# A change to a kernel

A Trainium2 kernel in raw Bass. Each change is traced through the code before it is run; then its result is given, and at the end why.

## The inputs

From the reference program:

~~~python
kernel_name = 'mk_sandwich_d2_jaxref_r8_11ab31'
~~~

The reference program's inputs, by name, type and shape:

~~~text
L0_attn_resid: float32 [1, 1024, 512]
L0_attn_Wq: float32 [512, 512]
L0_attn_Wk: float32 [512, 128]
L0_attn_Wv: float32 [512, 128]
L0_attn_Wo: float32 [512, 512]
L0_ffn_qweight_gu: uint32 [64, 2752]
L0_ffn_qzeros_gu: uint32 [4, 344]
L0_ffn_scales_gu: float32 [4, 2752]
L0_ffn_g_idx_gu: int32 [512]
L0_ffn_qweight_down: uint32 [172, 512]
L0_ffn_qzeros_down: uint32 [10, 64]
L0_ffn_scales_down: float32 [10, 512]
L0_ffn_g_idx_down: int32 [1376]
L1_attn_w_q: float32 [512, 4096]
L1_attn_w_k: float32 [512, 1024]
L1_attn_w_v: float32 [512, 1024]
L1_attn_w_o: float32 [4096, 512]
L1_ffn_W_base: float32 [512, 512]
L1_ffn_b_base: float32 [512]
L1_ffn_W_router: float32 [8, 512]
L1_ffn_lora_A: float32 [8, 16, 512]
L1_ffn_lora_B: float32 [8, 512, 16]
~~~

## The kernel

This version passes the check below. Parts that the changes do not touch are left out, as marked.

~~~python
from contextlib import ExitStack, contextmanager
import concourse.bass as bass
import concourse.mybir as mybir
F32 = mybir.dt.float32
F32R = mybir.dt.float32r
I32 = mybir.dt.int32
U32 = mybir.dt.uint32
ALU = mybir.AluOpType
ACT = mybir.ActivationFunctionType
AX = mybir.AxisListType
P = 128
T = 1024
D = 512
KT = D // P
TB = T // P
HALF = 512
EPS = 1e-5
MASKED = 1e30
HEADS = 32
KV = 8
GH = HEADS // KV
DH0 = D // HEADS
# ... lines 23 to 32 left out
class Core:
    def __init__(self, nc, ctx):
        self.nc, self.own = nc, []
        self.banks = [ctx.enter_context(nc.psum_tensor(f"bank{i}", [P, HALF], F32)) for i in range(4)]
        self.slots = [ctx.enter_context(nc.psum_tensor(f"slot{i}", [P, 2 * HALF], F32)) for i in range(2)]
    def sem(self, name):
        handle = self.nc.alloc_semaphore(name=name)
        self.own.append(handle)
        return handle
    @contextmanager
    def stage(self, name):
        before, self.own = self.own, []
        with ExitStack() as ctx:
            yield lambda n, shape, dt=F32: ctx.enter_context(self.nc.sbuf_tensor(f"{name}_{n}", shape, dt))
# ... lines 47 to 200 stand in the diff
    def __init__(self, core, name, consts, x_src, x_dst, out, ready, tiles, turned_to=None, turn_banks=None, keep=None):
        self.ident, _, self.eps, _ = consts
        self.keep = keep
        self.src = x_src.rearrange("(b p) d -> b p d", p=P)
        self.dst = None if x_dst is None else x_dst.rearrange("(b p) d -> b p d", p=P)
        self.out, self.ready, self.turn_banks, self.turned_to = out, ready, turn_banks, turned_to
        self.x, self.y, self.xn, self.small = tiles
        small = lambda n, i: self.small[:, n * TB * 6 + i * TB:n * TB * 6 + (i + 1) * TB]
        self.stats = [self.small[:, 2 * TB * 6 + i * TB * 6:2 * TB * 6 + (i + 1) * TB * 6].rearrange("p (b s) -> p b s", s=6) for i in range(2)]
        self.mv = [self.small[:, i * TB * 6:i * TB * 6 + 2 * TB].rearrange("p (b s) -> p b s", s=2) for i in range(2)]
        self.std = [small(i, 2) for i in range(2)]
        self.rstd = [small(i, 3) for i in range(2)]
        self.shift = [small(i, 4) for i in range(2)]
        sem = lambda n: core.sem(f"{name}_{n}")
        self.x_loaded = [sem(f"x_loaded{i}") for i in range(self.RING)]
        self.stored = [sem(f"stored{i}") for i in range(self.RING)]
        self.summed = [sem(f"summed{i}") for i in range(2)]
        self.spread = [sem(f"spread{i}") for i in range(2)]
        self.rooted = [sem(f"rooted{i}") for i in range(2)]
        self.inverted = [sem(f"inverted{i}") for i in range(2)]
        self.shifted = [sem(f"shifted{i}") for i in range(2)]
        self.y_ready, self.x_ready, self.xn_ready = sem("y_ready"), sem("x_ready"), sem("xn_ready")
        self.turned, self.hi, self.lo = sem("turned"), sem("hi"), sem("lo")
# ... lines 224 to 227 left out
                sb("xn", [P, 2, D])[:, :, :], sb("small", [P, Seam.SMALL])[:, :])
# ... lines 229 to 243 left out
    def gpsimd(self, pool, b):
# ... lines 245 to 247 left out
        to = self.x[:, r, :] if self.keep is None else self.keep[:, b, :]
        pool.tensor_tensor(to, self.y[:, r, :], self.shift[0][:, b:b + 1].to_broadcast([P, D]),
                           ALU.add).then_inc(self.x_ready, 1)
    def root(self, act, i, b):
        act.wait_ge(self.spread[i], b + 1)
        act.activation(self.std[i][:, b:b + 1], self.mv[i][:, b, 1:2], ACT.Sqrt, bias=self.eps[:, 0:1]).then_inc(self.rooted[i], 1)
    def scalar(self, act, s):
        last = self.turned_to is None
# ... lines 256 to 260 left out
        if 0 <= b < TB:
# ... lines 262 to 264 left out
            act.activation(self.xn[:, b % 2, :], self.y[:, b % self.RING, :], ACT.Identity, scale=self.rstd[1][:, b:b + 1],
                           bias=self.shift[1][:, b:b + 1]).then_inc(self.xn_ready, 1)
# ... lines 267 to 273 left out
    def statistics(self, dve, i, b, x):
        dve.bn_stats(self.stats[i][:, b, :], x).then_inc(self.summed[i], 1)
        dve.wait_ge(self.summed[i], b + 1)
        dve.bn_aggr(self.mv[i][:, b, :], self.stats[i][:, b, :]).then_inc(self.spread[i], 1)
# ... lines 278 to 284 left out
    def vector(self, dve, s):
        last = self.turned_to is None
# ... lines 287 to 293 left out
        if not last and 0 <= b < TB:
            dve.wait_ge(self.hi, b + 1)
            cols = slice(b * P, (b + 1) * P)
            dve.tensor_tensor(self.turned_to[1][:, :, cols], self.turn_banks[b % 2][:, :].rearrange("p (k t) -> p k t", k=KT),
                              self.turned_to[0][:, :, cols].bitcast(F32), ALU.subtract).then_inc(self.lo, 1)
        if s < TB:
            r = s % self.RING
            self.inverse(dve, 0, s)
            dve.wait_ge(self.x_loaded[r], 16 * (s // self.RING + 1))
            if s >= self.RING:
                dve.wait_ge(self.x_ready, s - self.RING + 1)
                if not last:
                    dve.wait_ge(self.xn_ready, s - self.RING + 1)
            dve.wait_ge(self.inverted[0], s + 1)
            dve.scalar_tensor_tensor(self.y[:, r, :], self.out(s), self.rstd[0][:, s:s + 1], self.x[:, r, :],
                                     ALU.mult, ALU.add).then_inc(self.y_ready, 1)
# ... lines 310 to 313 left out
    def tensor(self, pe, b):
        pe.wait_ge(self.xn_ready, b + 1)
# ... lines 316 to 318 left out
            t = pe.transpose(self.turn_banks[b % 2][:, k * P:(k + 1) * P], self.xn[:, b % 2, k * P:(k + 1) * P], self.ident[:, :])
        t.then_inc(self.turned, 1)
def products(pe, out, pairs, start=True, stop=True):
    for n, (w, m) in enumerate(pairs):
        mm = pe.matmul(out, w, m, start=start and n == 0, stop=stop and n == len(pairs) - 1)
# ... lines 324 to 413 stand in the diff
                pool.wait_ge(v_set, 1)
# ... lines 415 to 464 stand in the diff
                     scr[part, g0 * DH0:g1 * DH0, :].rearrange("(g i) t -> i g t", i=DH0)).then_inc(sem, 16)
UNITS0 = [(g, h) for g in range(KV) for h in ((0, 1) if g < KV - 1 else (1, 0))]
RING0, PT0, LEAD0 = 3, 5, 3
def layer0_order():
# ... lines 469 to 471 left out
    done = {}
# ... lines 473 to 475 left out
        done[item] = start + cost + HOP
# ... lines 477 to 485 left out
    while c_todo:
# ... lines 487 to 503 left out
        ready, _, it = min((e for e in able if e[0] <= start + 30), key=lambda e: e[1])
# ... lines 505 to 558 left out
def score_banks():
    home, after, users, at = [], [], [None] * 4, 0
    for g, h in UNITS0:
        for n in range(4 * GH):
# ... lines 563 to 565 left out
            after.append(max((users[b] for b in mine if users[b] is not None), default=None))
            for b in mine:
                users[b] = len(home) - 1
            at = (at + h + 1) % 4
# ... lines 570 to 576 stand in the diff
    DIMS = 3 * DH0
    pe_order, act_order, dve_order, pool_order, ring = layer0_order()
    s_index = {it: n for n, it in enumerate(it for it in dve_order if it[0] == "S")}
    quad = {it[1:]: n for n, it in enumerate(it for it in pe_order if it[0] == "PV")}
# ... lines 581 to 583 left out
    def score_bank(n, c0, c1):
        bank = s_home[n][0]
        return core.slots[bank // 2][:, bank % 2 * HALF + c0:bank % 2 * HALF + c1]
    with core.stage("a0") as sb:
# ... lines 588 to 591 left out
        mm = [sb(f"mm{i}", [P, P]) for i in range(2)]
# ... lines 593 to 608 left out
        with nc.Block() as block:
# ... lines 610 to 634 left out
            def _(pool):
# ... lines 636 to 639 left out
                for it in pool_order:
# ... lines 641 to 647 left out
                    if it[0] == "P":
# ... lines 649 to 653 left out
                        parts = mm[u % 2][:, 0:8 * GH].rearrange("p (s j b) -> p s j b", s=2, b=4)
# ... lines 655 to 670 left out
            def _(act):
                for it in act_order:
# ... lines 673 to 685 left out
                    elif it[0] == "T":
# ... lines 687 to 690 left out
                        act.activation(pt[n % PT][:, j, 0:w], ring_bank(it)[:, 0:w], ACT.Exp, scale=-1.0).then_inc(ring_free, 1)
                    else:
                        if u >= 2:
                            act.wait_ge(norm_done, u - 1)
                        act.activation(ctxt[u % 2][:, :, :, :].rearrange("p b j i -> p (b j i)"), ring_bank(it)[:, :],
                                       ACT.Copy).then_inc(ring_free, 1)
            @block.vector
            def _(dve):
                for it in dve_order:
                    u = it[1]
                    if it[0] == "S":
                        qb, j = it[2], it[3]
                        n, w = s_index[it], (qb + 1) * P
                        if j == 0 and qb == 4 * UNITS0[u][1] and u > LEAD0:
                            dve.wait_ge(m_ready, u - LEAD0)
                        dve.wait_ge(max_full, n + 1)
                        dve.tensor_tensor_reduce(junk[:, s_home[n][0] * HALF:s_home[n][0] * HALF + w], score_bank(n, 0, w), mask[:, T - w:T], 1.0, 3e38,
                                                 ALU.add, ALU.min, low[u % (LEAD0 + 1)][:, j, qb % 4:qb % 4 + 1]).then_inc(max_free, 1)
                    else:
                        dve.wait_ge(ring_free, ring["C", u] + 1)
                        if u >= 2:
                            dve.wait_ge(norm_done, u - 1)
                        dve.reciprocal(rsum[u % 2][:, :, :], ctxt[u % 2][:, :, :, DH0]).then_inc(rec_done, 1)
            @block.tensor
            def _(pe):
                for it in pe_order:
                    u = it[1]
                    g, h = UNITS0[u]
# ... lines 719 to 724 stand in the diff
                            pe.wait_ge(max_free, s_after[n] + 1)
                        for c0 in range(0, w, HALF):
                            c1 = min(c0 + HALF, w)
                            t = pe.matmul(score_bank(n, c0, c1), q_stack[g % QBUFS][:, h, j, qb % 4 * P:(qb % 4 + 1) * P],
# ... lines 729 to 731 left out
                    if it[0] == "PV":
# ... lines 733 to 736 left out
                        pe.wait_ge(ring_free, ring["T", u, kb, GH - 1] + 1)
# ... lines 738 to 762 left out
def attention(core, name, layer, consts, acc, xh, xl, io):
    nc = core.nc
    ident, mask, eps, ones = consts
# ... lines 766 to 826 left out
    with core.stage(name) as sb:
# ... lines 828 to 833 left out
        AJ = 2 if one else 1
        at_h, at_l, wo_h, wo_l = (io[n] for n in ("at_h", "at_l", "wo_h", "wo_l"))
        ahead_loaded = core.sem(f"{name}_ahead_loaded")
# ... lines 837 to 843 left out
            vt = sb("vt", [P, T])
            wkvh, wkvl = sb("wkvh", [P, KT, 2 * P], F32R), sb("wkvl", [P, KT, 2 * P], F32R)
        else:
            DQ = 4 * DH0
            q_stack = sb("q_stack", [DQ, GH, T], F32R)
            k_stack = sb("k_stack", [DQ, KV, T], F32R)
            v_pad = sb("v_pad", [P, TB, GH, P], F32R)
            spread = sb("spread", [P, TB, 2, GH, DH0])
            scale_of = sb("scale_of", [P, 2, HALF])
            scaled = sb("scaled", [P, 2, HALF])
# ... lines 854 to 863 left out
        w_hi = core.sem(f"{name}_w_hi")
# ... lines 865 to 870 left out
        turned = core.sem(f"{name}_turned")
# ... lines 872 to 884 left out
        W_TURN = [w for u in W_AT for w in W_AT[u]]
        W_LAST = [w for w in W_TURN if w[0] == "wo" or w[0] == "q" and w[1] < GH]
        NW = len(W_TURN)
# ... lines 888 to 1338 left out
            "wh": sb("f0_wh", [P, 2, KT, 2, P], F32R), "wl": sb("f0_wl", [P, 2, KT, 2, P], F32R),
            "dh": sb("f0_dh", [P, 2, D], F32R), "dl": sb("f0_dl", [P, 2, D], F32R),
            "shift": sb("f0_shift", [P, 1], U32),
            "raw": sb("f0_raw", [P, 2, 3 * HALF], U32), "nibble": sb("f0_nibble", [P, 2, 3 * HALF], U32)}
# ... lines 1343 to 1350 left out
def finish_layer0(core, consts, xh, xl, ctxn, wo_h, wo_l, x_src, x_dst, tables, io, zeros_scr):
    nc = core.nc
    ident, mask, eps, ones = consts
    GROUPS, TILES = DN_GROUPS, KT + FT
    with core.stage("s1") as sb:
# ... lines 1356 to 1359 left out
        shift, raw, nibble = tables["shift"], tables["raw"], tables["nibble"]
# ... lines 1361 to 1363 left out
        HOT = 80
# ... lines 1365 to 1372 left out
        wh, wl, dh, dl = (tables[n] for n in ("wh", "wl", "dh", "dl"))
# ... lines 1374 to 1385 left out
        selected, diff_done, weight_done, w_hi, w_lo = (core.sem(f"s1_{n}") for n in ("selected", "diff_done", "weight_done", "w_hi", "w_lo"))
# ... lines 1387 to 1605 left out
        shift, raw, nibble = tables["shift"], tables["raw"], tables["nibble"]
        diff = sb("diff", [P, 2, HALF])
        weight = sb("weight", [P, 2, HALF])
        wh, wl, dh, dl = (tables[n] for n in ("wh", "wl", "dh", "dl"))
# ... lines 1610 to 1628 left out
        ahead_loaded = core.sem("f0_ahead_loaded")
# ... lines 1630 to 1642 left out
        def chunk(t, par, c, F):
            if c == 2:
                return t[0:F, par, 2 * HALF:3 * HALF]
            return t[:, par, c * HALF:(c + 1) * HALF].rearrange("p (k s n) -> p k s n", k=2, s=2)[:, :, :, 0:F]
# ... lines 1647 to 1652 left out
            def _(sp):
                def body(f, par, F, F_next):
                    if F_next:
                        sp.wait_ge(S["unpacked"], f + 1)
                        load_nibbles(sp, io, raw, 1 - par, f + 1, F_next, S[f"raw_loaded{1 - par}"])
                sp.sem_inc(S["raw_loaded0"], LOADS)
                turns(sp, body)
                for b in range(way.RING):
                    way.load(sp, b)
                for to, src in ahead:
                    sp.dma_start(to, src).then_inc(ahead_loaded, 16)
                way.sync(sp)
                sp.wait_ge(ahead_loaded, 16 * len(ahead))
# ... lines 1666 to 1718 left out
                act.sem_inc(S["w_hi"], CHUNKS)
# ... lines 1720 to 1836 left out
         "bias": sb("m_bias", [1, D]), "before": sb("m_before", [P, EXPERTS, EXPERTS])}
# ... lines 1838 to 1841 left out
def finish_layer1(core, consts, acc, xh, xl, x_src, out, last, inputs):
    nc = core.nc
    ident, mask, eps, ones = consts
    ER = EXPERTS * RANK
    NH = ER + EXPERTS
    NW = D + NH
    ROUND = TB // 2
    with core.stage("m") as sb:
        w_raw, b_raw, bias, before = (inputs[n] for n in ("w_raw", "b_raw", "bias", "before"))
        at_h, at_l, wo_h, wo_l = (last[n] for n in ("at_h", "at_l", "wo_h", "wo_l"))
        wh, wl = sb("wh", [P, KT, NW], F32R), sb("wl", [P, KT, NW], F32R)
# ... lines 1853 to 1863 left out
        stats, mv = sb("stats", [P, TB, 6]), sb("mv", [P, TB, 2])
        std, rstd, shift = sb("std", [P, TB]), sb("rstd", [P, TB]), sb("shift", [P, TB])
        w_done, w_added, bias_zero = core.sem("m_w_done"), core.sem("m_w_added"), core.sem("m_bias_zero")
        w_hi, w_lo = core.sem("m_w_hi"), core.sem("m_w_lo")
# ... lines 1868 to 1870 left out
        out_done, summed, spread, rooted = (core.sem(f"m_{n}") for n in ("out_done", "summed", "spread", "rooted"))
        inverted, shifted, normed, o_ready = (core.sem(f"m_{n}") for n in ("inverted", "shifted", "normed", "o_ready"))
        stored = [core.sem(f"m_stored{i}") for i in range(4)]
# ... lines 1874 to 1879 left out
        dst = out.rearrange("(b p) d -> b p d", p=P)
# ... lines 1881 to 1884 left out
        with nc.Block() as block:
            @block.sync
            def _(sp):
                for b in range(TB):
                    way.load(sp, b)
                for b in range(TB):
                    sp.wait_ge(o_ready, b + 1)
                    sp.dma_start(dst[b], o[:, b % 4, :]).then_inc(stored[b % 4], 16)
                for i in range(4):
                    sp.wait_ge(stored[i], 32)
# ... lines 1895 to 1947 left out
                def root(b):
                    act.wait_ge(spread, b + 1)
                    act.activation(std[:, b:b + 1], mv[:, b, 1:2], ACT.Sqrt, bias=eps[:, 0:1]).then_inc(rooted, 1)
# ... lines 1951 to 2021 left out
                def statistics(b):
                    dve.wait_ge(out_done, b + 1)
                    dve.bn_stats(stats[:, b, :], out_bank(b)).then_inc(summed, 1)
                    dve.wait_ge(summed, b + 1)
                    dve.bn_aggr(mv[:, b, :], stats[:, b, :]).then_inc(spread, 1)
# ... lines 2027 to 2061 left out
            def _(pe):
# ... lines 2063 to 2075 left out
                def base(b):
# ... lines 2077 to 2095 left out
                def project(b):
                    if b >= 4:
                        pe.wait_ge(w_added, b - 3)
                    toks = slice(b * P, (b + 1) * P)
# ... lines 2100 to 2131 left out
def program(nc, io, out):
    with ExitStack() as ctx, ExitStack() as ctx_w:
        core = Core(nc, ctx)
        sb = lambda n, shape, dt=F32: ctx.enter_context(nc.sbuf_tensor(n, shape, dt))
        ident, mask, eps, ones = sb("ident", [P, P]), sb("mask", [P, T]), sb("eps", [P, 1]), sb("ones", [P, P])
        consts = (ident, mask, eps, ones)
        acc = sb("acc", [P, TB, D])
        x_scr = [nc.dram_tensor(f"x_after_{i}", (T, D), F32).ap() for i in range(2)]
# ... lines 2140 to 2158 stand in the diff
            fed = {"qgu": io["L0_ffn_qweight_gu"], "qdn": io["L0_ffn_qweight_down"], "qzeros_gu": io["L0_ffn_qzeros_gu"],
                   "qzeros_dn": io["L0_ffn_qzeros_down"], "scales_gu": io["L0_ffn_scales_gu"], "scales_dn": io["L0_ffn_scales_down"],
                   "idx_gu": io["L0_ffn_g_idx_gu"], "idx_dn": io["L0_ffn_g_idx_down"], "group": io["group"], "shift": io["shift"]}
            finish_layer0(core, consts, xh, xl, acc, wo_h, wo_l, resid, x_scr[0], tables, fed, zeros_scr)
            ctx_w.close()
            wq_raw = right(nc.sbuf_tensor("wq_raw", [P, 2, KT, P], F32, side="right"))
            wkv_raw = right(nc.sbuf_tensor("wkv_raw", [P, KT, 2 * P], F32, side="right"))
            ahead = [(wkv_raw[:, :, i * P:(i + 1) * P], io[f"L1_attn_w_{w}"].rearrange("(k p) n -> p k n", p=P)[:, :, 0:P])
# ... lines 2167 to 2170 left out
        last = {"at_h": sb("at_h", [P, 2, T], F32R), "at_l": sb("at_l", [P, 2, T], F32R),
                "wo_h": sb("wo_h1", [P, 2, D], F32R), "wo_l": sb("wo_l1", [P, 2, D], F32R)}
        inputs, loads = mixture_inputs(sb, io)
# ... lines 2174 to 2178 left out
def shape_constants():
# ... lines 2180 to 2185 left out
    scaled = np.where(freq < f32(lo / context), freq / f32(factor), freq)
    smooth = np.clip((f32(context) * freq - f32(lo)) / f32(hi - lo), f32(0), f32(1))
    mixed = (f32(1) - smooth) * (freq / f32(factor)) + smooth * freq
    mid = (freq >= f32(lo / context)) & (freq <= f32(hi / context))
    freq = np.where(mid, mixed, scaled).astype(f32)
# ... lines 2191 to 2198 stand in the diff
        "group": np.ascontiguousarray(np.broadcast_to(np.arange(DN_GROUPS, dtype=f32), (P, DN_GROUPS))),
        "before": np.ascontiguousarray(np.broadcast_to(np.tril(np.ones((EXPERTS, EXPERTS), f32), -1), (P, EXPERTS, EXPERTS))),
    }
_LAID_OUT = ["L1_ffn_W_base", "L1_ffn_W_router", "L1_ffn_lora_A", "L1_ffn_lora_B"]
# ... lines 2203 to 2212 left out
def kernel(**inputs):
# ... lines 2214 to 2223 left out
    io = {name: nc.dram_tensor(f"in_{name}", a.shape, mybir.dt.from_np(a.dtype), kind="ExternalInput").ap()
# ... lines 2225 to 2229 left out
~~~

## The check

Each version is built for the chip and then run in the instruction-level simulator with its race detector on. The run must end, and the outputs must be finite and agree with the reference within bounds. A version can fail by a data race, a semaphore race, a deadlock, NaN or inf, wrong values, a read of memory that it has not written, or a refusal by the build. The simulator fills memory that was never written with NaN and refuses most reads of bytes that still belong to an earlier tile. The race detector takes semaphore waits and drains, with what follows from them, as order. Queue order serves between TensorE's matmuls and transposes, except in the row-tile case below; on another engine it does not order a compute instruction's write after an earlier compute instruction's read, whatever the distance. It also counts as data races, when nothing orders them, two engines on one PSUM bank and 32-partition quadrant, reads included; two matmuls from different row tiles of one tiling mode into one bank and quadrant; and two Pool instructions in which different Q7 cores both read or both write the same 16 partitions, the cores being counted from each operand's start partition. A wait on an engine's compute instruction covers its earlier compute instructions. Most reads of SBUF or PSUM bytes last written under another tensor's name are refused, padding included.

## Change 1, to the kernel above

~~~diff
--- before.py
+++ after.py
@@ -47,154 +47,6 @@
             self.nc.clear_and_free_semaphores(self.own)
             self.nc.all_engine_barrier()
         self.own = before
-def constants(core, tensors, ident_d, mask_d):
-    nc = core.nc
-    ident, mask, eps, ones = tensors
-    loaded = core.sem("const_loaded")
-    set_ = core.sem("const_set")
-    with nc.Block() as block:
-        @block.sync
-        def _(sp):
-            sp.dma_start(ident[:, :], ident_d).then_inc(loaded, 16)
-            sp.dma_start(mask[:, :], mask_d).then_inc(loaded, 16)
-            sp.wait_ge(loaded, 32)
-        @block.vector
-        def _(dve):
-            dve.memset(eps[:, :], EPS).then_inc(set_, 1)
-            dve.memset(ones[:, :], 1.0).then_inc(set_, 1)
-            dve.wait_ge(set_, 2)
-def seam(core, name, consts, acc, xh, xl, x_src, x_dst, residual, last, ahead=(), on_pool=None):
-    nc = core.nc
-    ident, mask, eps, ones = consts
-    src = x_src.rearrange("(b p) d -> p b d", p=P)
-    dst = x_dst.rearrange("(b p) d -> p b d", p=P) if x_dst is not None else None
-    with core.stage(name) as sb:
-        x_in = sb("x_in", [P, TB, D]) if residual else acc
-        xn = sb("xn", [P, TB, D])
-        stats = [sb(f"stats{i}", [P, TB, 6]) for i in range(2)]
-        mv = [sb(f"mv{i}", [P, TB, 2]) for i in range(2)]
-        std = [sb(f"std{i}", [P, TB]) for i in range(2)]
-        rstd = [sb(f"rstd{i}", [P, TB]) for i in range(2)]
-        shift = sb("shift", [P, TB])
-        x_loaded = [core.sem(f"{name}_x_loaded{h}") for h in range(2)]
-        stored = core.sem(f"{name}_stored")
-        ahead_loaded = core.sem(f"{name}_ahead_loaded")
-        stat = core.sem(f"{name}_stat")
-        std_ready = core.sem(f"{name}_std_ready")
-        scaled = core.sem(f"{name}_scaled")
-        x_new = core.sem(f"{name}_x_new")
-        x_new_dve = core.sem(f"{name}_x_new_dve")
-        shifted = core.sem(f"{name}_shifted")
-        xn_ready = core.sem(f"{name}_xn_ready")
-        pool_step = core.sem(f"{name}_pool_step")
-        turned = core.sem(f"{name}_turned")
-        hi_ready = core.sem(f"{name}_hi_ready")
-        lo_ready = core.sem(f"{name}_lo_ready")
-        hb = TB // 2
-        with nc.Block() as block:
-            @block.sync
-            def _(sp):
-                for h in range(2):
-                    sp.dma_start(x_in[:, h * hb:(h + 1) * hb, :], src[:, h * hb:(h + 1) * hb, :]).then_inc(x_loaded[h], 16)
-                for to, src_ in ahead:
-                    sp.dma_start(to, src_).then_inc(ahead_loaded, 16)
-                if dst is not None:
-                    for h in range(2):
-                        if last and h:
-                            sp.wait_ge(x_new_dve, hb)
-                        else:
-                            sp.wait_ge(x_new, (h + 1) * hb)
-                        sp.dma_start(dst[:, h * hb:(h + 1) * hb, :], acc[:, h * hb:(h + 1) * hb, :]).then_inc(stored, 16)
-                    sp.wait_ge(stored, 32)
-                if ahead:
-                    sp.wait_ge(ahead_loaded, 16 * len(ahead))
-            @block.gpsimd
-            def _(pool):
-                for b in range(hb if last else TB) if residual else ():
-                    pool.wait_ge(x_loaded[b // hb], 16)
-                    pool.wait_ge(scaled, b + 1)
-                    pool.tensor_tensor(acc[:, b, :], acc[:, b, :], x_in[:, b, :], ALU.add).then_inc(x_new, 1)
-                if on_pool is not None:
-                    on_pool(pool, ahead_loaded, pool_step)
-            @block.scalar
-            def _(act):
-                for n in range((2 if residual else 0) + (0 if last else 2)):
-                    i, h = (n // 2 if residual else 1), n % 2
-                    act.wait_ge(stat, n * (2 * hb + 1) + 2 * hb)
-                    act.activation(std[i][:, h * hb:(h + 1) * hb], mv[i][:, h * hb:(h + 1) * hb, 1], ACT.Sqrt,
-                                   bias=eps[:, 0:1]).then_inc(std_ready, 1)
-                    if i:
-                        act.wait_ge(shifted, h + 1)
-                        for b in range(h * hb, (h + 1) * hb):
-                            act.activation(xn[:, b, :], acc[:, b, :], ACT.Identity, scale=rstd[1][:, b:b + 1],
-                                           bias=shift[:, b:b + 1]).then_inc(xn_ready, 1)
-                if not last:
-                    for n in range(2 * KT):
-                        act.wait_ge(turned, n + 1)
-                        k, h = n % KT, n // KT
-                        act.activation(xh[:, k, h * HALF:(h + 1) * HALF], core.banks[n % 4][:, :],
-                                       ACT.Copy).then_inc(hi_ready, 1)
-            @block.vector
-            def _(dve):
-                count = [0]
-                def statistics(i, h, ready):
-                    blocks = range(h * hb, (h + 1) * hb)
-                    for b in blocks:
-                        ready(b)
-                        dve.bn_stats(stats[i][:, b, :], acc[:, b, :]).then_inc(stat, 1)
-                    for n, b in enumerate(blocks):
-                        dve.wait_ge(stat, count[0] + n + 1)
-                        dve.bn_aggr(mv[i][:, b, :], stats[i][:, b, :]).then_inc(stat, 1)
-                    count[0] += 2 * hb
-                def root(i, h, n):
-                    dve.wait_ge(std_ready, n)
-                    dve.reciprocal(rstd[i][:, h * hb:(h + 1) * hb], std[i][:, h * hb:(h + 1) * hb]).then_inc(stat, 1)
-                    count[0] += 1
-                    dve.wait_ge(stat, count[0])
-                done = 0
-                if residual:
-                    for h in range(2):
-                        statistics(0, h, lambda b: None)
-                        done += 1
-                        root(0, h, done)
-                        for b in range(h * hb, (h + 1) * hb):
-                            dve.tensor_scalar(acc[:, b, :], acc[:, b, :], mv[0][:, b, 0:1], rstd[0][:, b:b + 1],
-                                              ALU.subtract, ALU.mult).then_inc(scaled, 1)
-                else:
-                    for h in range(2):
-                        dve.wait_ge(x_loaded[h], 16)
-                if last:
-                    dve.wait_ge(x_loaded[1], 16)
-                    for b in range(hb, TB):
-                        dve.wait_ge(scaled, b + 1)
-                        dve.tensor_tensor(acc[:, b, :], acc[:, b, :], x_in[:, b, :], ALU.add).then_inc(x_new_dve, 1)
-                    return
-                for h in range(2):
-                    statistics(1, h, (lambda b: dve.wait_ge(x_new, b + 1)) if residual else (lambda b: None))
-                    done += 1
-                    root(1, h, done)
-                    half = slice(h * hb, (h + 1) * hb)
-                    dve.scalar_tensor_tensor(shift[:, half], mv[1][:, half, 0], -1.0, rstd[1][:, half],
-                                             ALU.mult, ALU.mult).then_inc(shifted, 1)
-                for n in range(2 * KT):
-                    dve.wait_ge(hi_ready, n + 1)
-                    k, h = n % KT, n // KT
-                    cols = slice(h * HALF, (h + 1) * HALF)
-                    dve.tensor_tensor(xl[:, k, cols], core.banks[n % 4][:, :], xh[:, k, cols].bitcast(F32),
-                                      ALU.subtract).then_inc(lo_ready, 1)
-            @block.tensor
-            def _(pe):
-                if last:
-                    return
-                for n in range(2 * KT):
-                    k, h = n % KT, n // KT
-                    if n >= 4:
-                        pe.wait_ge(lo_ready, n - 3)
-                    for b in range(hb):
-                        pe.wait_ge(xn_ready, h * hb + b + 1)
-                        t = pe.transpose(core.banks[n % 4][:, b * P:(b + 1) * P], xn[:, h * hb + b, k * P:(k + 1) * P],
-                                         ident[:, :])
-                    t.then_inc(turned, 1)
 class Seam:
     RING = 4
     STEPS = TB + 3
@@ -324,90 +176,74 @@
     return mm
 def three(wh, wl, mh, ml):
     return [(wh, mh), (wh, ml), (wl, mh)]
-class Layer0Weights:
-    NW = 2 * D + 3 * P
-    SW = D + 2 * P
-    def __init__(self, raw, cos, sin, io):
-        self.raw, self.cos, self.sin = raw, cos, sin
-        cols = (("Wq", 0, D), ("Wk", D, D + P), ("Wv", D + P, self.SW))
-        self.loads = [(raw[:, :, a:b], io[f"L0_attn_{w}"].rearrange("(k p) n -> p k n", p=P)) for w, a, b in cols]
-        self.loads += [(cos[:, :], io["cos"]), (sin[:, :], io["sin"])]
-    def swap(self, pool, loaded, step):
-        view = lambda a, b: self.raw[:, :, a:b].rearrange("p k (h s i) -> p k h s i", s=2, i=DH0 // 2)
-        pool.wait_ge(loaded, 16 * len(self.loads))
-        for a, b, o in ((0, D, self.SW), (D, D + P, self.SW + D)):
-            for s in range(2):
-                pool.tensor_copy(view(o, o + b - a)[:, :, :, s, :], view(a, b)[:, :, :, 1 - s, :]).then_inc(step, 1)
-        pool.wait_ge(step, 4)
-def project_layer0(core, consts, xh, xl, weights, q_scr, k_scr, v32, k_stack, q_first):
+def project_layer0(core, consts, x, x_src, io, q_scr, k_scr, v32, k_stack, q_first, stacked):
     nc = core.nc
     ident, mask, eps, ones = consts
-    raw, cos, sin, NW, SW = weights.raw, weights.cos, weights.sin, weights.NW, weights.SW
-    QK = D // P + 1
+    QK, NW = D + P, D + 2 * P
+    STEPS = range(-3, TB + 2)
+    inside = lambda b: 0 <= b < TB
+    xn_bank = lambda b: core.banks[b % 2]
     with core.stage("p0") as sb:
+        raw = sb("raw", [P, KT, NW])
         wh = sb("wh", [P, KT, NW], F32R)
         wl = sb("wl", [P, KT, NW], F32R)
-        direct = sb("direct", [P, 2, HALF])
-        vt = direct[:, :, :].rearrange("p h t -> p (h t)")
-        swapped = sb("swapped", [P, 2, HALF])
-        rot = sb("rot", [P, 2, HALF])
-        rh = sb("rh", [P, 2, HALF], F32R)
-        rl = sb("rl", [P, 2, HALF], F32R)
-        w_hi = core.sem("p0_w_hi")
-        w_split = core.sem("p0_w_split")
-        vt_done, vt_copied = core.sem("p0_vt_done"), core.sem("p0_vt_copied")
-        proj = core.sem("p0_proj")
-        prod = core.sem("p0_prod")
-        rotated = core.sem("p0_rotated")
-        rh_ready, rl_ready = core.sem("p0_rh_ready"), core.sem("p0_rl_ready")
+        turn = sb("turn", [P, TB, 2, DH0])
+        stats = sb("stats", [P, TB, 6])
+        mv = sb("mv", [P, TB, 2])
+        std, rstd, shift = sb("std", [P, TB]), sb("rstd", [P, TB]), sb("shift", [P, TB])
+        xn = sb("xn", [P, 2, D])
+        xh = sb("xh", [P, 2, KT, P], F32R)
+        xl = sb("xl", [P, 2, KT, P], F32R)
+        direct = sb("direct", [P, 2, QK])
+        swapped = sb("swapped", [P, 2, QK])
+        rot = sb("rot", [P, 2, QK])
+        rh = sb("rh", [P, 2, QK], F32R)
+        rl = sb("rl", [P, 2, QK], F32R)
+        ident_loaded, turn_loaded, mask_loaded = core.sem("p0_ident_loaded"), core.sem("p0_turn_loaded"), core.sem("p0_mask_loaded")
+        x_loaded = [core.sem(f"p0_x_loaded{b}") for b in range(TB)]
+        w_loaded = [core.sem(f"p0_w_loaded{k}") for k in range(KT)]
+        w_hi, w_split = core.sem("p0_w_hi"), core.sem("p0_w_split")
+        const_set = core.sem("p0_const_set")
+        summed, spread, rooted = core.sem("p0_summed"), core.sem("p0_spread"), core.sem("p0_rooted")
+        inverted, shifted, xn_ready = core.sem("p0_inverted"), core.sem("p0_shifted"), core.sem("p0_xn_ready")
+        xn_turned, x_hi, x_lo = core.sem("p0_xn_turned"), core.sem("p0_x_hi"), core.sem("p0_x_lo")
+        projected, multiplied, rotated = core.sem("p0_projected"), core.sem("p0_multiplied"), core.sem("p0_rotated")
+        v_set, v_kept = core.sem("p0_v_set"), core.sem("p0_v_kept")
+        rot_turned, rot_hi, rot_lo = core.sem("p0_rot_turned"), core.sem("p0_rot_hi"), core.sem("p0_rot_lo")
         sent = [core.sem(f"p0_sent{i}") for i in range(2)]
-        v_proj, v_set, v_hi = core.sem("p0_v_proj"), core.sem("p0_v_set"), core.sem("p0_v_hi")
-        filled, stacked = core.sem("p0_filled"), core.sem("p0_stacked")
-        CH = 2 * QK
-        chunk = lambda n: ((n // 2 + QK - 1) % QK, n % 2)
-        W_PIECES = ((D + P, SW), (0, D + P), (SW, NW))
+        filled = core.sem("p0_filled")
+        parts = ((0, D, -DH0 ** -0.5, 2), (D, QK, 1.0, 3))
         with nc.Block() as block:
             @block.sync
             def _(sp):
-                for n in range(CH):
-                    m, h = chunk(n)
-                    sp.wait_ge(rl_ready, n + 1)
+                src = x_src.rearrange("(b p) d -> b p d", p=P)
+                load_x = lambda b: sp.dma_start(x[:, b, :], src[b]).then_inc(x_loaded[b], 16)
+                for b in range(3):
+                    load_x(b)
+                sp.dma_start(ident[:, :], io["ident"]).then_inc(ident_loaded, 16)
+                for k in range(KT):
+                    for w, c0, c1 in (("Wq", 0, D), ("Wk", D, QK), ("Wv", QK, NW)):
+                        sp.dma_start(raw[:, k, c0:c1], io[f"L0_attn_{w}"][k * P:(k + 1) * P, :]).then_inc(w_loaded[k], 16)
+                sp.dma_start(turn[:, :, :, :].rearrange("p b s i -> p (b s i)"), io["turn"]).then_inc(turn_loaded, 16)
+                for b in range(3, TB):
+                    load_x(b)
+                sp.dma_start(mask[:, :], io["mask"]).then_inc(mask_loaded, 16)
+                for b in range(TB):
+                    i, toks = b % 2, slice(b * P, (b + 1) * P)
+                    sp.wait_ge(rot_lo, 2 * (b + 1))
                     for part, r in ((0, rh), (1, rl)):
-                        out = (q_scr[part, m * P:(m + 1) * P, h * HALF:(h + 1) * HALF] if m < QK - 1
-                               else k_scr[part, :, h * HALF:(h + 1) * HALF])
-                        sp.dma_start(out, r[:, n % 2, :].bitcast(F32)).then_inc(sent[n % 2], 16)
-                    if n == 1:
-                        for i in range(2):
-                            sp.wait_ge(sent[i], 32)
-                        sp.wait_ge(filled, 2)
-                        load_stack(sp, k_stack, k_scr, 0, KV, (0, 0, 1), stacked)
-                    if n == 3:
-                        for i in range(2):
-                            sp.wait_ge(sent[i], 64)
-                        for i in range(2):
-                            load_stack(sp, q_first[:, i, :, :], q_scr[:, :, i * HALF:(i + 1) * HALF], 0, GH, (0, 1, 0), stacked)
-                for i in range(2):
-                    sp.wait_ge(sent[i], 32 * (CH // 2))
-                sp.wait_ge(stacked, 16 * 9)
-            @block.scalar
-            def _(act):
-                for a, b in W_PIECES:
-                    act.activation(wh[:, :, a:b], raw[:, :, a:b], ACT.Copy).then_inc(w_hi, 1)
-                for h in range(2):
-                    act.wait_ge(vt_done, h + 1)
-                    act.activation(vt[:, h * HALF:(h + 1) * HALF], core.banks[2 + h][:, :], ACT.Copy).then_inc(vt_copied, 1)
-                for n in range(CH):
-                    act.wait_ge(rotated, n + 1)
-                    if n >= 2:
-                        act.wait_ge(sent[n % 2], 32 * (n // 2))
-                    act.activation(rh[:, n % 2, :], rot[:, n % 2, :], ACT.Copy,
-                                   scale=(-DH0 ** -0.5 if chunk(n)[0] < QK - 1 else 1.0)).then_inc(rh_ready, 1)
-                act.wait_ge(v_proj, 1)
-                act.wait_ge(v_set, 2)
-                for b in range(2):
-                    act.activation(v32[:, 4 * b:4 * b + 4, :, 0:DH0], core.banks[b][:, :].rearrange("p (b g i) -> p b g i", b=4, i=DH0),
-                                   ACT.Copy).then_inc(v_hi, 1)
-                act.wait_ge(v_hi, 2)
+                        sp.dma_start(k_scr[part, :, toks], r[:, i, D:QK].bitcast(F32)).then_inc(sent[i], 16)
+                        sp.dma_start(q_scr[part, :, toks].rearrange("(m p) t -> p m t", p=P),
+                                     r[:, i, 0:D].bitcast(F32).rearrange("p (m t) -> p m t", t=P)).then_inc(sent[i], 16)
+                    if b % 4 == 3:
+                        half, toks = b // 4, slice(b // 4 * HALF, (b // 4 + 1) * HALF)
+                        for j in range(2):
+                            sp.wait_ge(sent[j], 128 * (half + 1))
+                        if half == 0:
+                            sp.wait_ge(filled, 2)
+                        load_stack(sp, k_stack[:, :, toks], k_scr[:, :, toks], 0, KV, (0, 0, 1), stacked[half])
+                        load_stack(sp, q_first[:, half, :, :], q_scr[:, :, toks], 0, GH, (0, 1, 0), stacked[half])
+                sp.wait_ge(mask_loaded, 16)
             @block.gpsimd
             def _(pool):
                 pool.memset(v32[:, :, :, :], 0.0).then_inc(v_set, 1)
@@ -415,50 +251,134 @@
                 pool.memset(v32[:, :, :, DH0:DH0 + 1], 1.0).then_inc(v_set, 1)
                 pool.memset(k_stack[:, :, :].bitcast(F32), -1.0).then_inc(filled, 1)
                 pool.memset(q_first[:, :, :, :].bitcast(F32), 0.0).then_inc(filled, 1)
+                for b in range(TB):
+                    pool.wait_ge(multiplied, 3 * (b + 1))
+                    if b >= 2:
+                        pool.wait_ge(rot_turned, b - 1)
+                    pool.tensor_tensor(rot[:, b % 2, :], direct[:, b % 2, :], swapped[:, b % 2, :], ALU.add).then_inc(rotated, 1)
+            @block.scalar
+            def _(act):
+                act.wait_ge(const_set, 2)
+                for s in STEPS:
+                    b = s + 1
+                    if inside(b):
+                        act.wait_ge(xn_turned, b + 1)
+                        if b >= 2:
+                            act.wait_ge(projected, b - 1)
+                        act.activation(xh[:, b % 2, :, :], xn_bank(b)[:, :].rearrange("p (k t) -> p k t", k=KT), ACT.Copy).then_inc(x_hi, 1)
+                    b = s - 2
+                    if inside(b):
+                        act.wait_ge(rot_turned, b + 1)
+                        if b >= 2:
+                            act.wait_ge(sent[b % 2], 64 * (b // 2))
+                        for c0, c1, scale, bank in parts:
+                            act.activation(rh[:, b % 2, c0:c1], core.banks[bank][:, 0:c1 - c0], ACT.Copy, scale=scale).then_inc(rot_hi, 1)
+                    b = s + 3
+                    if inside(b):
+                        act.wait_ge(spread, b + 1)
+                        act.activation(std[:, b:b + 1], mv[:, b, 1:2], ACT.Sqrt, bias=eps[:, 0:1]).then_inc(rooted, 1)
+                    b = s + 2
+                    if inside(b):
+                        act.wait_ge(shifted, b + 1)
+                        if b >= 2:
+                            act.wait_ge(xn_turned, b - 1)
+                        act.activation(xn[:, b % 2, :], x[:, b, :], ACT.Identity, scale=rstd[:, b:b + 1],
+                                       bias=shift[:, b:b + 1]).then_inc(xn_ready, 1)
+                    if s == -1:
+                        for k in range(KT):
+                            act.wait_ge(w_loaded[k], 48)
+                            act.activation(wh[:, k, :], raw[:, k, :], ACT.Copy).then_inc(w_hi, 1)
+                    b = s
+                    if inside(b):
+                        if b == 0:
+                            act.wait_ge(v_set, 2)
+                        act.wait_ge(projected, b + 1)
+                        act.activation(v32[:, b, :, 0:DH0], core.slots[b % 2][:, QK:NW].rearrange("p (g i) -> p g i", i=DH0),
+                                       ACT.Copy).then_inc(v_kept, 1)
             @block.vector
             def _(dve):
-                for n, (a, b) in enumerate(W_PIECES):
-                    dve.wait_ge(w_hi, n + 1)
-                    dve.tensor_tensor(wl[:, :, a:b], raw[:, :, a:b], wh[:, :, a:b].bitcast(F32),
-                                      ALU.subtract).then_inc(w_split, 1)
-                for n in range(CH):
-                    m, h = chunk(n)
-                    cols = slice(h * HALF, (h + 1) * HALF)
-                    scale = -DH0 ** -0.5 if m < QK - 1 else 1.0
-                    dve.wait_ge(proj, n + 1)
-                    dve.tensor_tensor(direct[:, n % 2, :], core.slots[n % 2][:, 0:HALF], cos[:, cols],
-                                      ALU.mult).then_inc(prod, 1)
-                    dve.tensor_tensor(swapped[:, n % 2, :], core.slots[n % 2][:, HALF:2 * HALF], sin[:, cols],
-                                      ALU.mult).then_inc(prod, 1)
-                    dve.wait_ge(prod, 2 * n + 2)
-                    dve.tensor_tensor(rot[:, n % 2, :], direct[:, n % 2, :], swapped[:, n % 2, :],
-                                      ALU.add).then_inc(rotated, 1)
-                    dve.wait_ge(rh_ready, n + 1)
-                    dve.scalar_tensor_tensor(rl[:, n % 2, :], rot[:, n % 2, :], scale, rh[:, n % 2, :].bitcast(F32),
-                                             ALU.mult, ALU.subtract).then_inc(rl_ready, 1)
+                dve.memset(eps[:, :], EPS).then_inc(const_set, 1)
+                dve.memset(ones[:, :], 1.0).then_inc(const_set, 1)
+                for s in STEPS:
+                    b = s + 3
+                    if inside(b):
+                        dve.wait_ge(x_loaded[b], 16)
+                        dve.bn_stats(stats[:, b, :], x[:, b, :]).then_inc(summed, 1)
+                    b = s + 1
+                    if inside(b):
+                        dve.wait_ge(x_hi, b + 1)
+                        dve.tensor_tensor(xl[:, b % 2, :, :], xn_bank(b)[:, :].rearrange("p (k t) -> p k t", k=KT),
+                                          xh[:, b % 2, :, :].bitcast(F32), ALU.subtract).then_inc(x_lo, 1)
+                    b = s + 3
+                    if inside(b):
+                        dve.wait_ge(summed, b + 1)
+                        dve.bn_aggr(mv[:, b, :], stats[:, b, :]).then_inc(spread, 1)
+                    b = s - 2
+                    if inside(b):
+                        if b >= 2:
+                            dve.wait_ge(sent[b % 2], 64 * (b // 2))
+                        for i, (c0, c1, scale, bank) in enumerate(parts):
+                            dve.wait_ge(rot_hi, 2 * b + i + 1)
+                            dve.scalar_tensor_tensor(rl[:, b % 2, c0:c1], core.banks[bank][:, 0:c1 - c0], scale,
+                                                     rh[:, b % 2, c0:c1].bitcast(F32), ALU.mult, ALU.subtract).then_inc(rot_lo, 1)
+                    b = s + 3
+                    if inside(b):
+                        dve.wait_ge(rooted, b + 1)
+                        dve.reciprocal(rstd[:, b:b + 1], std[:, b:b + 1]).then_inc(inverted, 1)
+                        dve.wait_ge(inverted, b + 1)
+                        dve.scalar_tensor_tensor(shift[:, b:b + 1], mv[:, b, 0:1], -1.0, rstd[:, b:b + 1],
+                                                 ALU.mult, ALU.mult).then_inc(shifted, 1)
+                    if s == -1:
+                        for k in range(KT):
+                            dve.wait_ge(w_hi, k + 1)
+                            dve.tensor_tensor(wl[:, k, :], raw[:, k, :], wh[:, k, :].bitcast(F32), ALU.subtract).then_inc(w_split, 1)
+                    b = s
+                    if inside(b):
+                        if b == 0:
+                            dve.wait_ge(turn_loaded, 16)
+                        dve.wait_ge(v_kept, b + 1)
+                        if b >= 2:
+                            dve.wait_ge(rotated, b - 1)
+                        view = lambda t: t.rearrange("p (h s i) -> p h s i", s=2, i=DH0 // 2)
+                        qk = core.slots[b % 2][:, 0:QK]
+                        dve.tensor_tensor(direct[:, b % 2, :].rearrange("p (h i) -> p h i", i=DH0), qk.rearrange("p (h i) -> p h i", i=DH0),
+                                          turn[:, b, 0, :].unsqueeze(1).to_broadcast([P, QK // DH0, DH0]), ALU.mult).then_inc(multiplied, 1)
+                        for h in range(2):
+                            dve.tensor_tensor(view(swapped[:, b % 2, :])[:, :, h, :], view(qk)[:, :, 1 - h, :],
+                                              turn[:, b, 1, h * DH0 // 2:(h + 1) * DH0 // 2].unsqueeze(1)
+                                              .to_broadcast([P, QK // DH0, DH0 // 2]), ALU.mult).then_inc(multiplied, 1)
             @block.tensor
             def _(pe):
-                pe.wait_ge(w_split, 1)
-                for h in range(2):
-                    cols, vc = slice(h * HALF, (h + 1) * HALF), slice(D + P, SW)
-                    products(pe, core.banks[2 + h][:, :], [pr for k in range(KT) for pr in three(
-                        wh[:, k, vc], wl[:, k, vc], xh[:, k, cols], xl[:, k, cols])]).then_inc(vt_done, 1)
-                pe.wait_ge(vt_copied, 2)
-                for b in range(TB):
-                    mm = pe.transpose(core.banks[b // 4][:, (b % 4) * P:(b % 4 + 1) * P], vt[:, b * P:(b + 1) * P], ident[:, :])
-                mm.then_inc(v_proj, 1)
-                pe.wait_ge(w_split, 3)
-                for n in range(CH):
-                    m, h = chunk(n)
-                    cols = slice(h * HALF, (h + 1) * HALF)
-                    if n >= 2:
-                        pe.wait_ge(prod, 2 * (n - 1))
-                    for s, base in ((0, 0), (1, SW)):
-                        wc = slice(base + m * P, base + (m + 1) * P)
-                        pairs = [pr for k in range(KT)
-                                 for pr in three(wh[:, k, wc], wl[:, k, wc], xh[:, k, cols], xl[:, k, cols])]
-                        mm = products(pe, core.slots[n % 2][:, s * HALF:(s + 1) * HALF], pairs)
-                    mm.then_inc(proj, 1)
+                pe.wait_ge(ident_loaded, 16)
+                for s in STEPS:
+                    b = s + 1
+                    if inside(b):
+                        pe.wait_ge(xn_ready, b + 1)
+                        if b >= 2:
+                            pe.wait_ge(x_lo, b - 1)
+                        for k in range(KT):
+                            t = pe.transpose(xn_bank(b)[:, k * P:(k + 1) * P], xn[:, b % 2, k * P:(k + 1) * P], ident[:, :])
+                        t.then_inc(xn_turned, 1)
+                    b = s
+                    if inside(b):
+                        pe.wait_ge(x_lo, b + 1)
+                        if b >= 2:
+                            pe.wait_ge(multiplied, 3 * (b - 1))
+                        if b == 0:
+                            pe.wait_ge(w_split, KT)
+                        for c0, c1 in ((0, D), (D, NW)):
+                            mm = products(pe, core.slots[b % 2][:, c0:c1], [pr for k in range(KT) for pr in three(
+                                xh[:, b % 2, k, :], xl[:, b % 2, k, :], wh[:, k, c0:c1], wl[:, k, c0:c1])])
+                        mm.then_inc(projected, 1)
+                    b = s - 1
+                    if inside(b):
+                        pe.wait_ge(rotated, b + 1)
+                        if b:
+                            pe.wait_ge(rot_lo, 2 * b)
+                        for c0, c1, _, bank in parts:
+                            for c in range(c0, c1, P):
+                                t = pe.transpose(core.banks[bank][:, c - c0:c - c0 + P], rot[:, b % 2, c:c + P], ident[:, :])
+                        t.then_inc(rot_turned, 1)
 def load_stack(sp, stack, scr, g0, g1, parts, sem):
     for n, part in enumerate(parts):
         sp.dma_start(stack[n * DH0:(n + 1) * DH0, :, :].bitcast(F32),
@@ -570,7 +490,7 @@
     return home, after
 def width0(h, kb):
     return HALF - P * (kb % 4) if kb // 4 == h else HALF
-def attention0(core, consts, v32, k_stack, q_first, q_scr, wo, wo_h, wo_l, ctxn):
+def attention0(core, consts, v32, k_stack, q_first, stacked, q_scr, wo, wo_h, wo_l, ctxn):
     nc = core.nc
     ident, mask, eps, ones = consts
     UNITS, RING, PT, QBUFS = 2 * KV, RING0, PT0, 3
@@ -719,6 +639,8 @@
                     if it[0] == "S":
                         qb, j = it[2], it[3]
                         n, w = s_index[it], (qb + 1) * P
+                        if u < 2 and qb == 4 * h and j == 0:
+                            pe.wait_ge(stacked[h], 16 * 6)
                         if g and g != UNITS0[u - 1][0] and qb == 4 * h and j == 0:
                             pe.wait_ge(q_loaded[g % QBUFS], (96 if g % QBUFS else 0) + 112 * (g // QBUFS))
                         if s_after[n] is not None:
@@ -2140,19 +2062,14 @@
         q_scr = nc.dram_tensor("q_parts", (2, D, T), F32).ap()
         k_scr = nc.dram_tensor("k_parts", (2, P, T), F32).ap()
         zeros_scr = nc.dram_tensor("zeros", (ZERO_ROWS, INTER // 4), F32).ap()
-        constants(core, consts, io["ident"], io["mask"])
         resid = io["L0_attn_resid"].rearrange("b t d -> (b t) d")
         with nc.sbuf_tensor("v32", [P, TB, KV, 2 * DH0], F32) as v32, nc.sbuf_tensor("k_stack", [P, KV, T], F32R) as k_stack, \
                 nc.sbuf_tensor("q_first", [P, 2, GH, HALF], F32R) as q_first:
-            with nc.sbuf_tensor("xh0", [P, KT, T], F32R) as xh, nc.sbuf_tensor("xl0", [P, KT, T], F32R) as xl:
-                with nc.sbuf_tensor("w0", [P, KT, Layer0Weights.NW], F32) as raw, nc.sbuf_tensor("cos", [P, T], F32) as cos, \
-                        nc.sbuf_tensor("sin", [P, T], F32) as sin:
-                    weights = Layer0Weights(raw, cos, sin, io)
-                    seam(core, "s0", consts, acc, xh, xl, resid, None, False, False, weights.loads, weights.swap)
-                    project_layer0(core, consts, xh, xl, weights, q_scr, k_scr, v32, k_stack, q_first)
+            stacked = [core.sem(f"stacked{i}") for i in range(2)]
+            project_layer0(core, consts, acc, resid, io, q_scr, k_scr, v32, k_stack, q_first, stacked)
             right = ctx_w.enter_context
             wo_h, wo_l = (right(nc.sbuf_tensor(n, [P, KT, D], F32R, side="right")) for n in ("wo_h", "wo_l"))
-            attention0(core, consts, v32, k_stack, q_first, q_scr, io["L0_attn_Wo"], wo_h, wo_l, acc)
+            attention0(core, consts, v32, k_stack, q_first, stacked, q_scr, io["L0_attn_Wo"], wo_h, wo_l, acc)
         xh, xl = sb("xh", [P, KT, T], F32R), sb("xl", [P, KT, T], F32R)
         with ExitStack() as ctx_f:
             tables = swiglu_tables(lambda n, shape, dt=F32: ctx_f.enter_context(nc.sbuf_tensor(n, shape, dt)))
@@ -2191,8 +2108,8 @@
     phase = (f32(2.0 * math.pi) * np.arange(T).astype(f32)[:, None] * freq[None, :]).astype(f32)
     cos, sin = np.cos(phase).T, np.sin(phase).T
     return {
-        "cos": np.ascontiguousarray(np.tile(np.concatenate([cos, cos]), (P // DH0, 1)), dtype=f32),
-        "sin": np.ascontiguousarray(np.tile(np.concatenate([-sin, sin]), (P // DH0, 1)), dtype=f32),
+        "turn": np.ascontiguousarray(np.stack([np.concatenate([cos, cos]).T, np.concatenate([-sin, sin]).T], axis=1)
+                                     .reshape(TB, P, 4 * DH0 // 2).transpose(1, 0, 2).reshape(P, TB * 2 * DH0), dtype=f32),
         "ident": np.eye(P, dtype=f32),
         "mask": np.concatenate([np.zeros((P, T - P), f32), np.triu(np.full((P, P), MASKED, f32), 1)], axis=1),
         "shift": (4 * (np.arange(P) % NIBBLES)).astype(np.uint32)[:, None],
~~~

### Trace

1. Hunks in order.
 - `constants` and `seam` go: loads of ident and mask, memsets of eps and ones, the first norm, xh and xl for layer 0.
 - `Layer0Weights` goes. `project_layer0` becomes a 13-step pipeline with tiles `raw, wh, wl, turn, xn, xh, xl, direct, swapped, rot, rh, rl`, banks 0-1 for turned xn, banks 2-3 for turned rot, and slots 0-1 for products.
 - Pool gains the rope sum; Act, DVE and PE get new loops.
 - `attention0` takes `stacked`, and PE waits on it.
 - `program` allocates `stacked` outside a stage.
 - Host constants: `turn` replaces `cos` and `sin`.

2. Constants. Who writes ident, mask, eps and ones now? SP loads ident (`pe.wait_ge(ident_loaded, 16)` precedes all PE work) and mask (`sp.wait_ge(mask_loaded, 16)` ends SP). DVE memsets eps and ones, and Act waits `const_set` 2 before its first Sqrt. Later users come after the stage's barrier.

3. Norm chain, b=0. DVE waits `x_loaded[0]` 16, then bn_stats, `summed` 1, bn_aggr, `spread` 1. Act's Sqrt increments `rooted` 1; DVE inverts, waits `inverted` 1 and writes shift. Act waits `shifted` 1, which also covers rstd. DVE's own read of `mv` follows `rooted`, which follows `spread`. The same-engine reads therefore have waits, as the Trainium skill's VectorE page requires.

4. xn ring. Act writes `xn[b%2]` after `xn_turned >= b-1`: for b=2 that is 1, the transposes of block 0. PE writes bank b%2 after `x_lo >= b-1`: for b=2, DVE has finished bank 0, and Act read it earlier, through `x_hi`. `xh[b%2]` is rewritten after `projected >= b-1`. `xl` has no wait of its own: is it a race with the matmuls of b-2? DVE waits `x_hi >= b+1`, and Act gave that after `projected >= b-1`. The chain closes it.

5. Products. NW=768, so the groups are columns 0:512 (first bank of the slot) and 512:768 (second bank). Each is a whole start/stop group in its own bank, so no `first_mm` clears another. Stationary xh is [128,128] and moving wh is up to 512 columns. `three(xh,xl,wh,wl)` gives hi·hi, hi·lo, lo·hi, so the output is [token, dim]. `w_split >= 4` covers wh as well, since DVE read it after `w_hi`. For b=2, PE waits `multiplied >= 3`, which is block 0 complete.

6. Act and DVE both read a slot. Do they share a bank at once? Act reads 640:768 and increments `v_kept`; DVE waits `v_kept >= b+1` before touching 0:640. Ordered. A DVE operand of 640 fp32 crosses two banks; the skill's advanced details say one instruction may read several PSUM banks.

7. Rope values. DH0=16, so there are 40 heads in 640 columns. `direct = qk * [cos,cos]`. Half h of `swapped` takes half 1-h times turn entry 1, columns 8h:8h+8, which is -sin and then sin. The old swapped weight copy did the same. Host: [T,2,16] reshaped to (8,128,32) and transposed to [128, 8*32], so token b*128+p lands at partition p, block b; this matches `turn [P,TB,2,DH0]`. DVE waits `turn_loaded` first.

8. `direct` and `swapped`: DVE rewrites for b=2 after `rotated >= 1`. Pool reads after `multiplied >= 3(b+1)`; its operands are SBUF tiles at partition 0, legal, and each core keeps its own partitions. Pool rewrites `rot[b%2]` after `rot_turned >= b-1`.

9. Banks 2-3. PE for b≥1 waits `rot_lo >= 2b`, all DVE reads of b-1, each after Act's read. DVE starts bank 2 at `rot_hi` 2b+1 while Act reads bank 3; these are different banks. q has four 128-column transposes in bank 2, k has one in bank 3. Scale -1/4 applies to q and 1 to k, as before.

10. Sends. Each b issues 4 DMAs, 64 counts. `rh` and `rl` of b=2 wait `sent[0] >= 64`; b=6 waits 192. The next DMAs on that semaphore need `rot_lo` of that later b, so they cannot fill an earlier count. At b=3 SP waits 128 on both, at b=7 256 on both: full totals. `rh` viewed as p m t matches `(m p) t`.

11. Stack loads. Half 0 first waits `filled` 2, so the memsets precede. Each half issues 3 k and 3 q DMAs, 96 counts. Do half-0 reads of scratch columns 0:512 meet later writes of columns 512:1024? The byte sets are disjoint.

12. The loads now outlive the stage. Their tiles `k_stack`, `q_first` and the semaphores belong to the outer scope, so the stage does not clear them. PE waits `stacked[h] >= 16 * 6` at unit 0 (h=0) and unit 1 (h=1). Unit 0 scores use keys up to 512 only, while half 1 may still be landing in 512:1024; disjoint. Unit 1 needs both halves, and PE has taken both waits. The `pe_order` lines are left out; the existing `q_loaded` wait uses the same first-item condition.

13. Deadlock. Steps run -3..9. At s=-1, PE turns xn 0, Act makes xh 0 and then roots block 2, DVE does stats 2, xl 0, aggr 2: Act passes `x_hi` before it needs `spread` 3. At s=0, Act waits `projected` 1 after xn 2; PE needs `x_lo` 1 and `w_split` 4, given at DVE's s=-1. At s=2, PE's turn of rot 1 needs `rot_lo` 2; DVE reaches it after `x_hi` 4, which needs only PE's earlier transpose in s=2. PE's product 2 needs `multiplied` 3 from DVE's s=0. At s=4, Act waits `sent[0]` 64, whose DMAs need only `rot_lo` 2. At s=9 block 7 uses rot turned at PE's s=8. No cycle.

14. Stage end. Final values are all waited somewhere: `v_kept` 8 on DVE, `rotated` 8 on PE, `multiplied` 24 on Pool, `rot_lo` 16 on SP, `x_lo` 8 on PE. v32 is complete before attention through `v_set`, `v_kept` and the barrier. The stage's tiles total about 75 KiB beside roughly 77 KiB outside, well under 208.

15. Forecast: nothing found fails. The riskiest access is PE's read of `k_stack` and `q_first` with loads still in flight across the barrier, closed by `pe.wait_ge(stacked[h], 16 * 6)`. The remaining doubt lies in the left-out order lines and in the stage-exit lines.

Verdict before the run: it passes the check (chance of passing: 82 in 100).

### Result

The version passed the check. It also gave the right result on a Trainium2 chip.

## Why change 1 passed

A near version deadlocked:

~~~text
DeadlockException: Deadlock detected!
simulate(): machine quiescent with 29 timeline(s) still parked — deadlock:
  core 0 I-141: parked on SemWait { wait: SyncWait { sync_type: semaphore, id: 130, ant_name: Some("p0_multiplied"), wait_mode: sem_ge_imm, wait_value: Some(3), wait_reg: None }, receive_overhead_ns: 35 }
  core 0 I-180: parked on SemWait { wait: SyncWait { sync_type: semaphore, id: 121, ant_name: Some("p0_spread"), wait_mode: sem_ge_imm, wait_value: Some(3), wait_reg: None }, receive_overhead_ns: 8 }
[cut]
~~~

From that version to this one (the hunks that bear on the fault; 5 others are left out):

~~~diff
--- before.py
+++ after.py
@@ -261,8 +261,4 @@
                 act.wait_ge(const_set, 2)
                 for s in STEPS:
-                    b = s + 3
-                    if inside(b):
-                        act.wait_ge(spread, b + 1)
-                        act.activation(std[:, b:b + 1], mv[:, b, 1:2], ACT.Sqrt, bias=eps[:, 0:1]).then_inc(rooted, 1)
                     b = s + 1
                     if inside(b):
@@ -282,4 +274,8 @@
                         for c0, c1, scale, bank in parts:
                             act.activation(rh[:, b % 2, c0:c1], core.banks[bank][:, 0:c1 - c0], ACT.Copy, scale=scale).then_inc(rot_hi, 1)
+                    b = s + 3
+                    if inside(b):
+                        act.wait_ge(spread, b + 1)
+                        act.activation(std[:, b:b + 1], mv[:, b, 1:2], ACT.Sqrt, bias=eps[:, 0:1]).then_inc(rooted, 1)
                     b = s + 2
                     if inside(b):
~~~

The easiest place to break is the order inside one step on Act and DVE. At `s = -1`, DVE runs `bn_stats` for block 2, then `dve.wait_ge(x_hi, b + 1)` with b=0 (value 1), and only afterwards `bn_aggr` for block 2, which raises `spread` to 3. Act must therefore give `x_hi` 1 before it asks for `spread` 3. In this version it does: the `ACT.Copy` into `xh` for b=0 stands before `act.wait_ge(spread, b + 1)` for b=2. That copy needs `xn_turned` 1, which PE gives from `xn_ready` 1, already issued by Act at `s = -2`.

The near version had the Sqrt block first. Act waited for `spread` 3 while DVE waited for `x_hi` 1, which stood behind that wait on Act: a cycle. The message prints `p0_spread` with wait_value 3, likely Act's wait. The wait on `p0_multiplied` at 3 is likely Pool's for b=0, a consequence: no projection had run. DVE's wait on `x_hi` is not in the printed part of the message.

The deciding rule comes from the code: each engine's waits block what follows them in its stream. The weight split at `s == -1` closes no cycle by trace (not run alone). The chip's correct result is separate evidence for this version.

The trace in hindsight. Step 13 decided it: "Act passes `x_hi` before it needs `spread` 3" is exactly the order the near version reversed.

One claim there is false. `x_hi` 4 is said to need "only PE's earlier transpose in s=2". Act's copy for b=3 also has `act.wait_ge(projected, b - 1)`, value 2, which PE gives at its `s = 1`. That comes earlier in PE's stream, so no cycle follows.

Recounted and right: 64 counts per block, 128 at b=3 and 256 at b=7 on each `sent`, 96 per `stacked`, about 75 KiB of stage tiles.

Step 12 rested on the left-out PE order and step 14 on the stage-exit lines. The pass settles both doubts for the simulator, and the chip run gave right values.

To carry over. When a software pipeline gives several engines blocks of different age in one step, list each engine's waits and increments in stream order for each step where blocks overlap, and check that none waits for an increment that stands behind the other's wait.
